# A change to a kernel

A Trainium2 kernel in Tile. Each change is traced through the code before it is run; then its result is given, and at the end why.

## The inputs

From the reference program:

~~~python
kernel_name = 'mk_sandwich_d1_jaxref_r4_b2c2d7'
_drawn_inputs = setup_inputs
def setup_inputs(seed: int=0):
    np.random.seed(seed)
    _w = jnp.asarray
    def _L0_attn_setup():
        import jax, jax.numpy as jnp
        import numpy as np
        import math
        B, T, D = (4, 1024, 512)
        H = 16
        HD = D // H
        L = 64
        K_TOP = 4
        key = jax.random.key(seed)
        ks = jax.random.split(key, 10)
        lim = 1.0 / math.sqrt(D)
        u = lambda k, shape: jax.random.uniform(k, shape, jnp.float32, -lim, lim)
        return {'hidden_states': jax.random.normal(ks[0], (B, T, D), jnp.float32), 'Wq': u(ks[1], (D, D)), 'bq': u(ks[2], (D,)), 'Wk': u(ks[3], (D, D)), 'bk': u(ks[4], (D,)), 'Wv': u(ks[5], (D, D)), 'bv': u(ks[6], (D,)), 'Wo': u(ks[7], (D, D)), 'bo': u(ks[8], (D,)), 'latent_keys': jax.random.normal(ks[9], (L, D), jnp.float32) * 0.1}
    _L0_attn_in = _L0_attn_setup()
    def _L0_ffn_setup():
        import jax, jax.numpy as jnp
        import numpy as np
        D_MODEL = 512
        D_EXPERT = 2048
        EPS = 1e-08
        def ternary_quant(w):
            scale = jnp.mean(jnp.abs(w)) + EPS
            q = jnp.clip(jnp.round(w / scale), -1.0, 1.0) * scale
            return w + jax.lax.stop_gradient(q - w)
        key = jax.random.key(seed)
        k_x, k_up, k_gate, k_down = jax.random.split(key, 4)
        std_in = 1.0 / np.sqrt(D_MODEL)
        std_exp = 1.0 / np.sqrt(D_EXPERT)
        return {'x': jax.random.normal(k_x, (4, 512, D_MODEL), dtype=jnp.float32), 'W_up': jax.random.normal(k_up, (D_EXPERT, D_MODEL), dtype=jnp.float32) * std_in, 'W_gate': jax.random.normal(k_gate, (D_EXPERT, D_MODEL), dtype=jnp.float32) * std_in, 'W_down': jax.random.normal(k_down, (D_MODEL, D_EXPERT), dtype=jnp.float32) * std_exp}
    _L0_ffn_in = _L0_ffn_setup()
    _d = {'L0_attn_hidden_states': _L0_attn_in['hidden_states'], 'L0_attn_Wq': _L0_attn_in['Wq'], 'L0_attn_bq': _L0_attn_in['bq'], 'L0_attn_Wk': _L0_attn_in['Wk'], 'L0_attn_bk': _L0_attn_in['bk'], 'L0_attn_Wv': _L0_attn_in['Wv'], 'L0_attn_bv': _L0_attn_in['bv'], 'L0_attn_Wo': _L0_attn_in['Wo'], 'L0_attn_bo': _L0_attn_in['bo'], 'L0_attn_latent_keys': _L0_attn_in['latent_keys'], 'L0_ffn_W_up': _L0_ffn_in['W_up'], 'L0_ffn_W_gate': _L0_ffn_in['W_gate'], 'L0_ffn_W_down': _L0_ffn_in['W_down']}
    _x0 = _d['L0_attn_hidden_states']
    _d['L0_attn_hidden_states'] = jax.random.normal(jax.random.fold_in(jax.random.key(seed), 1), (2, 2048, 512), dtype=_x0.dtype)
    del _x0
    return _d
def setup_inputs(seed=0):
    import zlib
    import numpy as np
    out = dict(_drawn_inputs(seed))
    spreads = {}
    factors = {'L0_attn_bq': 3.303}
    for name, (base, spread) in spreads.items():
        noise = np.random.default_rng([zlib.crc32(name.encode()), seed]).standard_normal(out[name].shape)
        drawn = base * np.exp(spread * noise) if base else spread * noise
        out[name] = jnp.asarray(drawn.astype(out[name].dtype))
    for name, factor in factors.items():
        out[name] = (out[name] * factor).astype(out[name].dtype)
    return out
~~~

## The kernel

This version passes the check below. Lines that stand in the diff are not repeated here, as marked.

~~~python
import math
from contextlib import ExitStack
import concourse.bass as bass
import concourse.tile as tile
from concourse import mybir
from concourse.masks import make_identity
from concourse._compat import with_exitstack
F32 = mybir.dt.float32
F32R = mybir.dt.float32r
AF = mybir.ActivationFunctionType
ALU = mybir.AluOpType
AX = mybir.AxisListType
P = 128
H = 16
HD = 32
L = 64
K_TOP = 4
LN_EPS = 1e-5
QUANT_EPS = 1e-8
MAGIC = 1.5 * 2.0**23
PAD = -3.0e38
TAKEN = -3.2e38
@with_exitstack
def latent_attention_ternary_glu(
    ctx: ExitStack,
    tc: tile.TileContext,
    x_in: bass.AP,
    wqT: bass.AP,
    wvT: bass.AP,
    woT: bass.AP,
    bqv: bass.AP,
    bo: bass.AP,
    latk: bass.AP,
    latv: bass.AP,
    wuT: bass.AP,
    wgT: bass.AP,
    wdT: bass.AP,
    out: bass.AP,
):
    nc = tc.nc
    NT, D = x_in.shape
    E = wuT.shape[1]
    DC = D // P
    EC = E // P
    TB = 512
    TT = TB // P
# ... lines 47 to 70 stand in the diff
    bqv_sb = wpool.tile([P, 2, DC], F32, name="bqv_sb")
    bo_sb = wpool.tile([P, D], F32, name="bo_sb")
    lk = wpool.tile([P, DC, 2 * L], F32, name="lk")
    lv = wpool.tile([P, H // 2, HP], F32, name="lv")
    nc.sync.dma_start(out=wq, in_=wqT.rearrange("(c p) n -> p c n", p=P))
    nc.sync.dma_start(out=lk, in_=latk)
    nc.sync.dma_start(out=bqv_sb, in_=bqv)
    nc.sync.dma_start(out=wv, in_=wvT.rearrange("(c p) n -> p c n", p=P))
# ... lines 79 to 104 stand in the diff
    nc.gpsimd.memset(ones, 1.0)
    minus_half = wpool.tile([P, TT], F32, name="minus_half")
    nc.gpsimd.memset(minus_half, -0.5)
    minus_magic = wpool.tile([P, 1], F32, name="minus_magic")
# ... lines 109 to 124 stand in the diff
        nc.vector.tensor_scalar(sc, total, 1.0 / (P * DC * CH), QUANT_EPS, ALU.mult, ALU.add)
# ... lines 126 to 196 stand in the diff
                    nc.tensor.matmul(
                        pls[pr][:, t * P : (t + 1) * P],
# ... lines 199 to 370 stand in the diff
    from concourse.bass_utils import run_bass_kernel_spmd
    a = {k.removeprefix("L0_attn_").removeprefix("L0_ffn_"): np.asarray(v) for k, v in inputs.items()}
    x = a["hidden_states"]
    B, T, D = x.shape
    lat = a["latent_keys"].reshape(L, H, HD)
    latk = np.zeros((P, D // P, 2 * L), lat.dtype)
    latv = np.zeros((P, H // 2, 2 * HD), lat.dtype)
    for h in range(H):
        c, j = divmod(h, P // HD)
        i = h % 2
        latk[j * HD : (j + 1) * HD, c, i * L : (i + 1) * L] = lat[:, h, :].T
        latv[i * L : (i + 1) * L, h // 2, i * HD : (i + 1) * HD] = lat[:, h, :]
    arrays = {
        "x": x.reshape(B * T, D),
        "wqT": a["Wq"].T,
        "wvT": a["Wv"].T,
        "woT": a["Wo"].T,
        "bqv": np.stack([a["bq"].reshape(-1, P).T, a["bv"].reshape(-1, P).T], axis=1),
        "bo": a["bo"].reshape(1, D),
        "latk": latk,
        "latv": latv,
        "wuT": a["W_up"].T,
        "wgT": a["W_gate"].T,
        "wdT": a["W_down"].T,
    }
    arrays = {f"in_{k}": np.ascontiguousarray(v) for k, v in arrays.items()}
    nc = bacc.Bacc("TRN2", target_bir_lowering=False, num_devices=1, dynamic_dma_scratch_size=1024)
    args = [
        nc.dram_tensor(k, v.shape, mybir.dt.from_np(v.dtype), kind="ExternalInput").ap()
        for k, v in arrays.items()
    ]
    args.append(nc.dram_tensor("out_x", (B * T, D), F32, kind="ExternalOutput").ap())
    with tile.TileContext(nc) as tc:
        latent_attention_ternary_glu(tc, *args)
    r = run_bass_kernel_spmd(nc, [arrays], core_ids=[0])
    return r.results[0]["out_x"].reshape(B, T, D)
~~~

## The check

Each version is built for the chip and then run in the instruction-level simulator with its race detector on. The run must end, and the outputs must be finite and agree with the reference within bounds. A version can fail by a data race, a semaphore race, a deadlock, NaN or inf, wrong values, a read of memory that it has not written, or a refusal by the build. The simulator fills memory that was never written with NaN and refuses most reads of bytes that still belong to an earlier tile. Tile gives a tile its slot at its first write; tiles of one tag take their slots in the order in which the code first writes them, while other ready work may be reordered; a deadlock over slots is found when the kernel is built. The race detector takes semaphore waits and drains, with what follows from them, as order. Queue order serves between TensorE's matmuls and transposes, except in the row-tile case below; on another engine it does not order a compute instruction's write after an earlier compute instruction's read, whatever the distance. It also counts as data races, when nothing orders them, two engines on one PSUM bank and 32-partition quadrant, reads included; two matmuls from different row tiles of one tiling mode into one bank and quadrant; and two Pool instructions in which different Q7 cores both read or both write the same 16 partitions, the cores being counted from each operand's start partition. A wait on an engine's compute instruction covers its earlier compute instructions. Most reads of SBUF or PSUM bytes last written under another tensor's name are refused, padding included.

## Change 1, to the kernel above

~~~diff
--- before.py
+++ after.py
@@ -47,24 +47,28 @@
     NB = NT // TB
     G = 2 * TT
     HP = P // 2
-    LW = L + K_TOP
     wpool = ctx.enter_context(tc.tile_pool(name="weights", bufs=1))
     work = ctx.enter_context(tc.tile_pool(name="work", bufs=2))
     small = ctx.enter_context(tc.tile_pool(name="small", bufs=4))
     ps_at = ctx.enter_context(tc.tile_pool(name="ps_at", bufs=2, space=bass.MemoryType.PSUM))
     ps_up = ctx.enter_context(tc.tile_pool(name="ps_up", bufs=1, space=bass.MemoryType.PSUM))
     ps_acc = ctx.enter_context(tc.tile_pool(name="ps_acc", bufs=TT, space=bass.MemoryType.PSUM))
+    ctx.enter_context(tc.manual_schedule())
     def at_psum(name):
         return ps_at.tile([P, 512], F32, tag="at", name=name)
+    def acc_psum(name):
+        return ps_acc.tile([P, D], F32, tag="acc", name=name)
+    def transposed(which, b, name, dtype):
+        return work.tile([P, DC, TB], dtype, tag=f"{which}{b % 2}", name=name, bufs=1)
+    x_tiles = {}
     def load_x(b):
-        tiles = []
+        x_tiles[b] = []
         for t in range(TT):
-            xt = work.tile([P, D], F32, tag="x", name=f"x_{b}_{t}", bufs=8)
+            xt = work.tile([P, D], F32, tag="x", name=f"x_{b}_{t}", bufs=3 * TT)
             r = b * TB + t * P
             nc.sync.dma_start(out=xt, in_=x_in[r : r + P, :])
-            tiles.append(xt)
-        return tiles
-    x_tiles = {0: load_x(0)}
+            x_tiles[b].append(xt)
+    load_x(0)
     wq = wpool.tile([P, DC, D], F32, name="wq")
     wv = wpool.tile([P, DC, D], F32, name="wv")
     wo = wpool.tile([P, DC, D], F32, name="wo")
@@ -79,26 +83,27 @@
     nc.sync.dma_start(out=lv, in_=latv)
     nc.sync.dma_start(out=bo_sb, in_=bo.to_broadcast([P, D]))
     CH = E
+    hT_0 = transposed("X", 0, "hT_0", F32)
+    attnT_0 = transposed("Y", 0, "attnT_0", F32)
     raw = {"u": [], "g": [], "d": []}
-    for c in range(DC):
-        w = wpool.tile([P, CH], F32, tag="chunk", name=f"raw_u_{c}", bufs=3 * DC)
-        nc.sync.dma_start(out=w, in_=wuT[c * P : (c + 1) * P, :])
-        raw["u"].append(w)
-    for c in range(DC):
-        w = wpool.tile([P, CH], F32, tag="chunk", name=f"raw_g_{c}", bufs=3 * DC)
-        nc.sync.dma_start(out=w, in_=wgT[c * P : (c + 1) * P, :])
-        raw["g"].append(w)
+    for n, src in (("u", wuT), ("g", wgT)):
+        for c in range(DC):
+            w = wpool.tile([P, CH], F32, tag="chunk", name=f"raw_{n}_{c}", bufs=3 * DC)
+            nc.sync.dma_start(out=w, in_=src[c * P : (c + 1) * P, :])
+            raw[n].append(w)
     nc.sync.dma_start(out=wo, in_=woT.rearrange("(c p) n -> p c n", p=P))
     for c in range(DC):
         if c < DC - 1:
             w = wpool.tile([P, CH], F32, tag="chunk", name=f"raw_d_{c}", bufs=3 * DC)
         else:
-            w = work.tile([P, CH], F32, tag="hT", name=f"raw_d_{c}", bufs=4)
+            w = work.tile([P, CH], F32, tag="X1", name=f"raw_d_{c}", bufs=1)
         nc.sync.dma_start(
             out=w.rearrange("p (c n) -> p c n", n=D),
             in_=wdT[c * E // 4 : (c + 1) * E // 4, :].rearrange("(c p) n -> p c n", p=P),
         )
         raw["d"].append(w)
+    junk = work.tile([P, CH], F32, tag="Y1", name="junk", bufs=1)
+    load_x(1)
     ident = wpool.tile([P, P], F32, name="ident")
     make_identity(nc, ident)
     ones = wpool.tile([P, P], F32, name="ones")
@@ -109,16 +114,13 @@
     nc.gpsimd.memset(minus_magic, -MAGIC)
     tern = {"u": [], "g": [], "d": []}
     scales = {}
-    def ternary(n):
-        chunks = raw[n]
-        part = small.tile([P, DC], F32, tag="wpart", name=f"part_{n}")
-        for c, w in enumerate(chunks):
-            nc.vector.tensor_reduce(
-                part[:, c : c + 1], w, AX.X, ALU.add, apply_absolute_value=True
-            )
-            yield
+    inverses = {}
+    sums = {n: wpool.tile([P, DC], F32, name=f"sums_{n}") for n in raw}
+    def sum_abs(n, c):
+        nc.scalar.activation(junk, raw[n][c], AF.Abs, accum_out=sums[n][:, c : c + 1])
+    def scale(n):
         tot = at_psum(f"tot_{n}")
-        nc.tensor.matmul(tot[:, :DC], lhsT=ones, rhs=part, start=True, stop=True)
+        nc.tensor.matmul(tot[:, :DC], lhsT=ones, rhs=sums[n], start=True, stop=True)
         total = small.tile([P, 1], F32, tag="wtotal", name=f"total_{n}")
         nc.vector.tensor_reduce(total, tot[:, :DC], AX.X, ALU.add)
         sc = wpool.tile([P, 1], F32, name=f"scale_{n}")
@@ -126,71 +128,82 @@
         scales[n] = sc
         inv = wpool.tile([P, 1], F32, name=f"inv_{n}")
         nc.vector.reciprocal(inv, sc)
-        for c, w in enumerate(chunks):
-            nc.vector.tensor_scalar(w, w, inv, MAGIC, ALU.mult, ALU.add)
-            q = wpool.tile([P, CH], F32R, tag="chunk", name=f"tern_{n}_{c}", bufs=3 * DC)
-            nc.scalar.activation(q, w, AF.Sign, bias=minus_magic)
-            tern[n].append(q)
-            yield
-    def ln_stats(srcs, name, scale=None):
-        n = len(srcs)
-        mv = small.tile([P, n, 2], F32, tag="mv", name=f"mv_{name}")
-        for i, s in enumerate(srcs):
-            st = small.tile([P, 6], F32, tag="st", name=f"st_{name}_{i}")
-            nc.vector.bn_stats(st, s)
-            nc.vector.bn_aggr(mv[:, i, :], st)
-        rs = small.tile([P, n], F32, tag="rs", name=f"rs_{name}")
-        square = 1.0 if scale is None else scale[1]
-        nc.gpsimd.tensor_scalar(rs, mv[:, :, 1], square, LN_EPS, ALU.mult, ALU.add)
-        nc.gpsimd.tensor_tensor(rs, rs, minus_half[:, :n], ALU.pow)
-        if scale is not None:
-            nc.gpsimd.tensor_scalar(rs, rs, scale[0], 0.0, ALU.mult, ALU.add)
-        return mv, rs
-    def ln_apply(dst, src, mv, rs, i):
-        nc.vector.tensor_scalar(
-            dst, src, mv[:, i, 0:1], rs[:, i : i + 1], ALU.subtract, ALU.mult
-        )
-    def ln_transposed(srcs, name, split):
-        mv, rs = ln_stats(srcs, name)
-        hT = work.tile([P, DC, TB], F32R if split else F32, tag="hT", name=f"hT_{name}", bufs=4)
-        lT = work.tile([P, DC, TB], F32R, tag="hT", name=f"lT_{name}", bufs=4) if split else None
-        for t in range(TT):
-            h = work.tile([P, D], F32, tag="row", name=f"h_{name}_{t}", bufs=3)
-            ln_apply(h, srcs[t], mv, rs, t)
-            pt = at_psum(f"pt_{name}_{t}")
-            for c in range(DC):
-                nc.tensor.transpose(pt[:, c * P : (c + 1) * P], h[:, c * P : (c + 1) * P], ident)
-            dst = hT[:, :, t * P : (t + 1) * P]
-            src = pt.rearrange("p (c k) -> p c k", k=P)
-            if split:
+        inverses[n] = inv
+    def rounded(n, c, engine):
+        w = raw[n][c]
+        engine.tensor_scalar(w, w, inverses[n], MAGIC, ALU.mult, ALU.add)
+    def sign(n, c):
+        q = wpool.tile([P, CH], F32R, tag="chunk", name=f"tern_{n}_{c}", bufs=3 * DC)
+        nc.scalar.activation(q, raw[n][c], AF.Sign, bias=minus_magic)
+        tern[n].append(q)
+    class Norm:
+        def __init__(self, name):
+            self.name = name
+            self.mv = small.tile([P, TT, 2], F32, tag="mv", name=f"mv_{name}")
+            self.rs = small.tile([P, TT], F32, tag="rs", name=f"rs_{name}")
+        def stats(self, t, src):
+            st = small.tile([P, 6], F32, tag="st", name=f"st_{self.name}_{t}")
+            nc.vector.bn_stats(st, src)
+            nc.vector.bn_aggr(self.mv[:, t, :], st)
+        def rstd(self, lo, hi, scale=None):
+            rs = self.rs[:, lo:hi]
+            square = 1.0 if scale is None else scale[1]
+            nc.gpsimd.tensor_scalar(rs, self.mv[:, lo:hi, 1], square, LN_EPS, ALU.mult, ALU.add)
+            nc.gpsimd.tensor_tensor(rs, rs, minus_half[:, : hi - lo], ALU.pow)
+            if scale is not None:
+                nc.gpsimd.tensor_scalar(rs, rs, scale[0], 0.0, ALU.mult, ALU.add)
+        def apply(self, dst, src, t):
+            nc.vector.tensor_scalar(
+                dst, src, self.mv[:, t, 0:1], self.rs[:, t : t + 1], ALU.subtract, ALU.mult
+            )
+    def row(name):
+        return work.tile([P, D], F32, tag="row", name=name, bufs=4)
+    def transpose_row(h, name):
+        pt = at_psum(f"pt_{name}")
+        for c in range(DC):
+            nc.tensor.transpose(pt[:, c * P : (c + 1) * P], h[:, c * P : (c + 1) * P], ident)
+        return pt.rearrange("p (c k) -> p c k", k=P)
+    class Attention:
+        def __init__(self, b, hT=None, attnT=None):
+            self.b = b
+            self.x = x_tiles[b]
+            self.hT = hT
+            self.attnT = attnT
+            self.norm_a = Norm(f"a{b}")
+            self.norm_o = Norm(f"o{b}")
+            self.norm_f = Norm(f"f{b}")
+            self.rows = {}
+            self.qT, self.w, self.top, self.m8, self.left, self.wT, self.pv = ({} for _ in range(7))
+            self.po = {}
+        def a_stats(self, t):
+            self.norm_a.stats(t, self.x[t])
+        def a_rstd(self, lo, hi):
+            self.norm_a.rstd(lo, hi)
+        def a_apply(self, t):
+            self.rows["a", t] = row(f"h_a{self.b}_{t}")
+            self.norm_a.apply(self.rows["a", t], self.x[t], t)
+        def a_trans(self, t, engine=None):
+            if self.hT is None:
+                self.hT = transposed("X", self.b, f"hT_{self.b}", F32)
+            src = transpose_row(self.rows.pop(("a", t)), f"a{self.b}_{t}")
+            dst = self.hT[:, :, t * P : (t + 1) * P]
+            if engine is nc.vector:
+                nc.vector.tensor_copy(dst, src)
+            else:
                 nc.scalar.copy(dst, src)
-                nc.vector.tensor_tensor(
-                    lT[:, :, t * P : (t + 1) * P], src, dst.bitcast(F32), ALU.subtract
-                )
-            elif t % 2 == 0:
-                nc.scalar.copy(dst, src)
-            else:
-                nc.vector.tensor_copy(dst, src)
-            if t % 2 == 1:
-                yield
-        return (hT, lT) if split else hT
-    h2T = {}
-    def attention(b):
-        x = x_tiles[b]
-        hT = yield from ln_transposed(x, f"a{b}", False)
-        attnT = work.tile([P, DC, TB], F32, tag="hT", name=f"attnT_{b}", bufs=4)
-        def logits(c):
-            nm = f"{b}_{c}"
+        def q(self, c):
+            nm = f"{self.b}_{c}"
             pq = at_psum(f"pq_{nm}")
             for k in range(DC):
                 nc.tensor.matmul(
-                    pq, lhsT=wq[:, k, c * P : (c + 1) * P], rhs=hT[:, k, :],
+                    pq, lhsT=wq[:, k, c * P : (c + 1) * P], rhs=self.hT[:, k, :],
                     start=(k == 0), stop=(k == DC - 1),
                 )
-            qT = work.tile([P, TB], F32, tag="qT", name=f"qT_{nm}", bufs=2)
-            nc.scalar.activation(qT, pq, AF.Identity, bias=bqv_sb[:, 0, c : c + 1])
-            ws = []
-            pls = [at_psum(f"pl_{nm}_{pr}") for pr in range(2)]
+            self.qT[c] = work.tile([P, TB], F32, tag="qT", name=f"qT_{nm}", bufs=2)
+            nc.scalar.activation(self.qT[c], pq, AF.Identity, bias=bqv_sb[:, 0, c : c + 1])
+        def l(self, c):
+            qT = self.qT.pop(c)
+            pls = [at_psum(f"pl_{self.b}_{c}_{pr}") for pr in range(2)]
             for t in range(TT):
                 for pr in range(2):
                     rows = slice(pr * HP, (pr + 1) * HP)
@@ -199,172 +212,381 @@
                         lhsT=qT[rows, t * P : (t + 1) * P], rhs=lk[rows, c, :],
                         start=True, stop=True, tile_position=(pr * HP, 0),
                     )
-            for hf, pl in enumerate(pls):
-                w = work.tile([P, G, LW], F32, tag="w", name=f"w_{nm}_{hf}", bufs=2)
-                left = work.tile([P, G, LW], F32, tag="left", name=f"left_{nm}_{hf}", bufs=1)
-                m8 = small.tile([P, G, 8], F32, tag="m8", name=f"m8_{nm}_{hf}")
-                ri = small.tile([P, G], F32, tag="ri", name=f"ri_{nm}_{hf}")
-                nc.gpsimd.memset(w[:, :, L:LW], PAD)
+            for pr in range(2):
+                i = 2 * c + pr
+                self.w[i] = work.tile([P, G, L], F32, tag="w", name=f"w_{self.b}_{i}", bufs=4)
                 nc.scalar.activation(
-                    w[:, :, 0:L], pl.rearrange("p (g l) -> p g l", l=L), AF.Copy,
+                    self.w[i], pls[pr].rearrange("p (g l) -> p g l", l=L), AF.Copy,
                     scale=1.0 / math.sqrt(HD),
                 )
-                for g in range(G):
-                    nc.vector.max(m8[:, g, :], w[:, g, 0:L])
-                nc.vector.memset(m8[:, :, K_TOP:8], PAD)
-                for g in range(G):
-                    nc.vector.match_replace(left[:, g, :], m8[:, g, :], w[:, g, :], TAKEN)
-                top = m8[:, :, 0:1]
-                nc.vector.tensor_tensor(
-                    w[:, :, 0:L], w[:, :, 0:L], top.to_broadcast([P, G, L]), ALU.subtract
-                )
-                nc.vector.tensor_tensor(
-                    w[:, :, L:LW], m8[:, :, 0:K_TOP], top.to_broadcast([P, G, K_TOP]),
-                    ALU.subtract,
-                )
-                nc.scalar.activation(w, w, AF.Exp)
-                nc.vector.tensor_reduce(ri, w[:, :, L:LW], AX.X, ALU.add)
-                nc.vector.reciprocal(ri, ri)
-                nc.vector.scalar_tensor_tensor(
-                    w[:, :, 0:L], left[:, :, 0:L], TAKEN, w[:, :, 0:L], ALU.is_equal, ALU.mult
-                )
-                pk = work.tile([P, G, L], F32, tag="pk", name=f"pk_{nm}_{hf}", bufs=4)
-                nc.vector.tensor_tensor(
-                    pk, w[:, :, 0:L],
-                    ri.rearrange("p (g o) -> p g o", o=1).to_broadcast([P, G, L]), ALU.mult,
-                )
-                ws.append(pk)
-            return ws
-        def values(c, ws):
-            nm = f"{b}_{c}"
-            wT = work.tile([P, 2, TB], F32, tag="wT", name=f"wT_{nm}", bufs=1)
+        def m(self, i):
+            m8 = small.tile([P, G, 8], F32, tag="m8", name=f"m8_{self.b}_{i}", bufs=2)
+            self.m8[i] = m8
+            for g in range(G):
+                nc.vector.max(m8[:, g, :], self.w[i][:, g, :])
+            nc.vector.memset(m8[:, :, K_TOP:8], PAD)
+        def r(self, i):
+            w, m8 = self.w[i], self.m8.pop(i)
+            left = work.tile([P, G, L], F32, tag="left", name=f"left_{self.b}_{i}", bufs=1)
+            self.left[i] = left
+            for g in range(G):
+                nc.vector.match_replace(left[:, g, :], m8[:, g, :], w[:, g, :], TAKEN)
+            best = m8[:, :, 0:1]
+            nc.vector.tensor_tensor(w, w, best.to_broadcast([P, G, L]), ALU.subtract)
+            self.top[i] = small.tile([P, G, K_TOP], F32, tag="top", name=f"top_{self.b}_{i}", bufs=2)
+            nc.vector.tensor_tensor(
+                self.top[i], m8[:, :, 0:K_TOP], best.to_broadcast([P, G, K_TOP]), ALU.subtract
+            )
+        def e(self, i):
+            nc.scalar.activation(self.top[i], self.top[i], AF.Exp)
+            nc.scalar.activation(self.w[i], self.w[i], AF.Exp)
+        def n(self, i):
+            w = self.w[i]
+            ri = small.tile([P, G], F32, tag="ri", name=f"ri_{self.b}_{i}")
+            nc.vector.tensor_reduce(ri, self.top.pop(i), AX.X, ALU.add)
+            nc.vector.reciprocal(ri, ri)
+            nc.vector.scalar_tensor_tensor(
+                w, self.left.pop(i), TAKEN, w, ALU.is_equal, ALU.mult
+            )
+            nc.vector.tensor_tensor(
+                w, w, ri.rearrange("p (g o) -> p g o", o=1).to_broadcast([P, G, L]), ALU.mult
+            )
+        def t(self, c):
+            nm = f"{self.b}_{c}"
+            self.wT[c] = work.tile([P, 2, TB], F32, tag="wT", name=f"wT_{nm}", bufs=1)
             for pr in range(2):
+                w = self.w.pop(2 * c + pr)
                 pw = at_psum(f"pw_{nm}_{pr}")
                 for t in range(TT):
                     nc.tensor.transpose(
-                        pw[:, t * P : (t + 1) * P], ws[pr][:, 2 * t : 2 * t + 2, :], ident
+                        pw[:, t * P : (t + 1) * P], w[:, 2 * t : 2 * t + 2, :], ident
                     )
-                if pr == 0:
-                    nc.scalar.copy(wT[:, pr, :], pw)
-                else:
-                    nc.vector.tensor_copy(wT[:, pr, :], pw)
-            pv = at_psum(f"pv_{nm}")
+                nc.scalar.copy(self.wT[c][:, pr, :], pw)
+        def v(self, c):
+            if self.attnT is None:
+                self.attnT = transposed("Y", self.b, f"attnT_{self.b}", F32)
+            self.pv[c] = at_psum(f"pv_{self.b}_{c}")
             for k in range(DC):
                 nc.tensor.matmul(
-                    pv, lhsT=wv[:, k, c * P : (c + 1) * P], rhs=hT[:, k, :],
+                    self.pv[c], lhsT=wv[:, k, c * P : (c + 1) * P], rhs=self.hT[:, k, :],
                     start=(k == 0), stop=False,
                 )
+        def y(self, c):
+            pv, wT = self.pv.pop(c), self.wT.pop(c)
             for pr in range(2):
                 nc.tensor.matmul(
                     pv[pr * HP : (pr + 1) * HP, :], lhsT=lv[:, 2 * c + pr, :], rhs=wT[:, pr, :],
                     start=False, stop=True, tile_position=(0, pr * HP),
                 )
-            nc.vector.tensor_scalar(
-                attnT[:, c, :], pv, bqv_sb[:, 1, c : c + 1], None, ALU.add
+            nc.scalar.activation(
+                self.attnT[:, c, :], pv, AF.Identity, bias=bqv_sb[:, 1, c : c + 1]
             )
-        ws = {0: logits(0)}
-        yield
-        for c in range(1, DC):
-            ws[c] = logits(c)
-            yield
-            values(c - 1, ws.pop(c - 1))
-            yield
-        yield
-        values(DC - 1, ws.pop(DC - 1))
-        yield
-        for hf in range(TT // 2):
-            os = []
-            for t in (2 * hf, 2 * hf + 1):
-                po = at_psum(f"po_{b}_{t}")
-                for c in range(DC):
+        def o(self, t, chunks=range(DC), psum=at_psum):
+            if t not in self.po:
+                self.po[t] = psum(f"po_{self.b}_{t}")
+            for c in chunks:
+                nc.tensor.matmul(
+                    self.po[t], lhsT=self.attnT[:, c, t * P : (t + 1) * P], rhs=wo[:, c, :],
+                    start=(c == 0), stop=(c == DC - 1),
+                )
+        def o_bias(self, t):
+            o = self.rows["o", t] = row(f"o_{self.b}_{t}")
+            nc.vector.tensor_tensor(o, self.po.pop(t), bo_sb, ALU.add)
+            self.norm_o.stats(t, o)
+        def o_rstd(self, lo, hi):
+            self.norm_o.rstd(lo, hi)
+        def o_apply(self, t, engine=nc.gpsimd):
+            o = self.rows.pop(("o", t))
+            self.norm_o.apply(o, o, t)
+            engine.tensor_tensor(self.x[t], self.x[t], o, ALU.add)
+        def f_stats(self, t):
+            self.norm_f.stats(t, self.x[t])
+        def f_rstd(self, lo, hi):
+            self.norm_f.rstd(lo, hi)
+        def f_apply(self, t):
+            self.rows["f", t] = row(f"h_f{self.b}_{t}")
+            self.norm_f.apply(self.rows["f", t], self.x[t], t)
+        def f_alloc(self):
+            self.hi = transposed("X", self.b, f"hT_f{self.b}", F32R)
+            self.lo = transposed("Y", self.b, f"lT_f{self.b}", F32R)
+        def f_trans(self, t):
+            src = transpose_row(self.rows.pop(("f", t)), f"f{self.b}_{t}")
+            dst = self.hi[:, :, t * P : (t + 1) * P]
+            nc.scalar.copy(dst, src)
+            nc.vector.tensor_tensor(
+                self.lo[:, :, t * P : (t + 1) * P], src, dst.bitcast(F32), ALU.subtract
+            )
+    class Experts:
+        def __init__(self, b, parts):
+            self.b = b
+            self.parts = parts
+            self.pu, self.pg, self.h, self.hid = {}, {}, {}, {}
+            self.norm = Norm(f"y{b}")
+        def up(self, n, e):
+            p = ps_up.tile([P, TB], F32, tag=n, name=f"p{n}_{self.b}_{e}")
+            for k in range(DC):
+                for i, part in enumerate(self.parts):
                     nc.tensor.matmul(
-                        po, lhsT=attnT[:, c, t * P : (t + 1) * P], rhs=wo[:, c, :],
-                        start=(c == 0), stop=(c == DC - 1),
+                        p, lhsT=tern[n][k][:, e * P : (e + 1) * P], rhs=part[:, k, :],
+                        start=(k == 0 and i == 0), stop=(k == DC - 1 and i == 1),
                     )
-                o = work.tile([P, D], F32, tag="row", name=f"o_{b}_{t}", bufs=3)
-                nc.vector.tensor_tensor(o, po, bo_sb, ALU.add)
-                os.append(o)
-            mv, rs = ln_stats(os, f"o{b}_{hf}")
-            for i, o in enumerate(os):
-                ln_apply(o, o, mv, rs, i)
-                xt = x[2 * hf + i]
-                nc.gpsimd.tensor_tensor(xt, xt, o, ALU.add)
-            yield
-        h2T[b] = yield from ln_transposed(x, f"f{b}", True)
-    def feed_forward(b, others):
-        parts = h2T.pop(b)
-        acc = [
-            ps_acc.tile([P, D], F32, tag="acc", name=f"acc_{b}_{t}") for t in range(TT)
-        ]
-        def down(e, hid):
+            (self.pu if n == "u" else self.pg)[e] = p
+        def tanh(self, e):
+            self.h[e] = work.tile([P, TB], F32, tag="hid", name=f"h_{self.b}_{e}", bufs=2)
+            nc.scalar.activation(self.h[e], self.pu[e], AF.Tanh, scale=half_u[0])
+        def silu(self, e):
+            nc.vector.scalar_tensor_tensor(
+                self.h[e], self.h[e], 1.0, self.pu.pop(e), ALU.add, ALU.mult
+            )
+        def gate(self, e):
+            nc.vector.tensor_tensor(self.h[e], self.h[e], self.pg.pop(e), ALU.mult)
+        def high(self, e):
+            hi = work.tile([P, TB], F32R, tag="hid_hi", name=f"hi_{self.b}_{e}", bufs=2)
+            nc.scalar.copy(hi, self.h[e])
+            self.hid[e] = [hi]
+        def low(self, e):
+            lo = work.tile([P, TB], F32R, tag="hid_lo", name=f"lo_{self.b}_{e}", bufs=2)
+            nc.vector.tensor_tensor(lo, self.h.pop(e), self.hid[e][0].bitcast(F32), ALU.subtract)
+            self.hid[e].append(lo)
+        def down(self, e):
+            if e == 0:
+                self.acc = [acc_psum(f"acc_{self.b}_{t}") for t in range(TT)]
             wd = tern["d"][e // DC][:, (e % DC) * D : (e % DC + 1) * D]
+            hid = self.hid.pop(e)
             for t in range(TT):
                 for i, part in enumerate(hid):
                     nc.tensor.matmul(
-                        acc[t], lhsT=part[:, t * P : (t + 1) * P], rhs=wd,
+                        self.acc[t], lhsT=part[:, t * P : (t + 1) * P], rhs=wd,
                         start=(e == 0 and i == 0), stop=(e == EC - 1 and i == 1),
                     )
-        before = None
-        for e in range(EC):
-            pu = ps_up.tile([P, TB], F32, tag="up", name=f"pu_{b}_{e}")
-            pg = ps_up.tile([P, TB], F32, tag="gate", name=f"pg_{b}_{e}")
-            for n, p in (("u", pu), ("g", pg)):
-                for k in range(DC):
-                    for i, part in enumerate(parts):
-                        nc.tensor.matmul(
-                            p, lhsT=tern[n][k][:, e * P : (e + 1) * P], rhs=part[:, k, :],
-                            start=(k == 0 and i == 0), stop=(k == DC - 1 and i == 1),
-                        )
-            h = work.tile([P, TB], F32, tag="hid", name=f"h_{b}_{e}", bufs=2)
-            hi = work.tile([P, TB], F32R, tag="hid_hi", name=f"hi_{b}_{e}", bufs=2)
-            lo = work.tile([P, TB], F32R, tag="hid_lo", name=f"lo_{b}_{e}", bufs=2)
-            nc.scalar.activation(h, pu, AF.Tanh, scale=half_u[0])
-            nc.vector.scalar_tensor_tensor(h, h, 1.0, pu, ALU.add, ALU.mult)
-            nc.vector.tensor_tensor(h, h, pg, ALU.mult)
-            nc.scalar.copy(hi, h)
-            nc.vector.tensor_tensor(lo, h, hi.bitcast(F32), ALU.subtract)
-            if before is not None:
-                down(*before)
-            before = (e, (hi, lo))
-            next(others, None)
-        down(*before)
-        x = x_tiles.pop(b)
-        mv, rs = ln_stats(acc, f"y{b}", out_scale)
-        for t in range(TT):
-            y = work.tile([P, D], F32, tag="row", name=f"y_{b}_{t}", bufs=3)
-            ln_apply(y, acc[t], mv, rs, t)
-            nc.gpsimd.tensor_tensor(x[t], x[t], y, ALU.add)
-            r = b * TB + t * P
-            nc.sync.dma_start(out=out[r : r + P, :], in_=x[t])
+        def y_stats(self, t):
+            self.norm.stats(t, self.acc[t])
+        def y_rstd(self, lo, hi):
+            self.norm.rstd(lo, hi, out_scale)
+        def y_out(self, t, engine=nc.gpsimd):
+            x = x_tiles[self.b][t]
+            y = row(f"y_{self.b}_{t}")
+            self.norm.apply(y, self.acc[t], t)
+            engine.tensor_tensor(x, x, y, ALU.add)
+            r = self.b * TB + t * P
+            nc.sync.dma_start(out=out[r : r + P, :], in_=x)
     half_u = []
     out_scale = []
-    def prepare():
-        yield from ternary("u")
-        half = wpool.tile([P, 1], F32, name="half_u")
-        nc.vector.tensor_scalar_mul(half, scales["u"], 0.5)
-        half_u.append(half)
-        yield from ternary("g")
-        yield from ternary("d")
-        first = wpool.tile([P, 1], F32, name="out_scale")
-        square = wpool.tile([P, 1], F32, name="out_square")
-        nc.vector.tensor_scalar(first, half, scales["g"], scales["d"], ALU.mult, ALU.mult)
-        nc.vector.tensor_tensor(square, first, first, ALU.mult)
-        out_scale.extend((first, square))
-    prep = prepare()
-    for _ in attention(0):
-        for _ in range(2):
-            next(prep, None)
-    for _ in prep:
-        pass
+    A = Attention(0, hT_0, attnT_0)
+    for t in range(TT):
+        A.a_stats(t)
+        if t % 2:
+            A.a_rstd(t - 1, t + 1)
+    for t in range(TT):
+        A.a_apply(t)
+        A.a_trans(t, nc.vector if t % 2 else nc.scalar)
+    A.q(0)
+    sum_abs("u", 0)
+    A.l(0)
+    sum_abs("u", 1)
+    A.q(1)
+    A.m(0)
+    A.r(0)
+    A.e(0)
+    sum_abs("u", 2)
+    sum_abs("u", 3)
+    for i in range(8):
+        c = i // 2
+        if i < 7:
+            A.m(i + 1)
+        A.n(i)
+        if i < 7:
+            A.r(i + 1)
+            A.e(i + 1)
+        if i % 2 == 0:
+            if c < DC - 1:
+                A.l(c + 1)
+        else:
+            A.t(c)
+            if c + 2 < DC:
+                A.q(c + 2)
+            A.v(c)
+            A.y(c)
+            for t in range(TT):
+                A.o(t, [c], acc_psum)
+        if i == 0:
+            scale("u")
+            half = wpool.tile([P, 1], F32, name="half_u")
+            nc.vector.tensor_scalar_mul(half, scales["u"], 0.5)
+            half_u.append(half)
+            for k in range(DC):
+                rounded("u", k, nc.gpsimd)
+        elif i == 1:
+            sum_abs("g", 0)
+            sum_abs("g", 1)
+        elif i == 2:
+            sign("u", 0)
+            sum_abs("g", 2)
+        elif i == 3:
+            sum_abs("g", 3)
+            sign("u", 1)
+            scale("g")
+            for k in range(DC):
+                rounded("g", k, nc.gpsimd)
+        elif i == 4:
+            sign("u", 2)
+            sign("u", 3)
+        elif i == 5:
+            sign("g", 0)
+            sign("g", 1)
+        elif i == 6:
+            sign("g", 2)
+            sum_abs("d", 0)
+        else:
+            sign("g", 3)
+            sum_abs("d", 1)
+            sum_abs("d", 2)
+            sum_abs("d", 3)
+    nxt = Attention(1)
+    A.o_bias(0)
+    A.o_bias(1)
+    A.o_rstd(0, 2)
+    A.o_bias(2)
+    A.o_bias(3)
+    A.o_rstd(2, 4)
+    for t in range(TT):
+        nxt.a_stats(t)
+    nxt.a_rstd(0, 4)
+    for t in range(TT):
+        A.o_apply(t, nc.vector if t % 2 else nc.gpsimd)
+    for t in range(TT):
+        A.f_stats(t)
+        if t % 2:
+            A.f_rstd(t - 1, t + 1)
+    A.f_alloc()
+    for t in range(TT):
+        A.f_apply(t)
+    for t in range(TT):
+        A.f_trans(t)
+    scale("d")
+    first = wpool.tile([P, 1], F32, name="out_scale")
+    square = wpool.tile([P, 1], F32, name="out_square")
+    nc.vector.tensor_scalar(first, half, scales["g"], scales["d"], ALU.mult, ALU.mult)
+    nc.vector.tensor_tensor(square, first, first, ALU.mult)
+    out_scale.extend((first, square))
+    for k in range(DC):
+        rounded("d", k, nc.gpsimd)
+    def pieces(A, after):
+        at = {(e, k): [] for e in range(EC) for k in range(4)}
+        def put(e, k, f, *args):
+            at[e, k].append(lambda: f(*args))
+        put(0, 0, A.a_apply, 0)
+        put(0, 0, A.a_apply, 1)
+        put(0, 1, A.a_trans, 0)
+        put(0, 1, A.a_trans, 1)
+        put(0, 1, A.a_apply, 2)
+        put(0, 1, A.a_apply, 3)
+        put(0, 2, A.a_trans, 2)
+        put(0, 2, A.a_trans, 3)
+        put(1, 0, A.q, 0)
+        put(1, 1, A.l, 0)
+        put(2, 0, A.q, 1)
+        put(2, 2, A.l, 1)
+        put(3, 0, A.q, 2)
+        put(4, 0, A.q, 3)
+        put(5, 1, A.l, 2)
+        put(7, 1, A.l, 3)
+        for i in range(8):
+            put(2 + i, 0, A.m, i)
+            put(2 + i, 2, A.r, i)
+            put(3 + i, 3, A.e, i)
+            put(3 + i, 1, A.n, i)
+        for c in range(DC):
+            put(4 + 2 * c, 2, A.t, c)
+            put(5 + 2 * c, 0, A.v, c)
+            put(5 + 2 * c, 0, A.y, c)
+        put(11, 1, A.o, 0)
+        put(11, 2, A.o, 1)
+        put(11, 2, A.o_bias, 0)
+        put(12, 0, A.o, 2)
+        put(12, 0, A.o_bias, 1)
+        put(12, 0, A.o_rstd, 0, 2)
+        put(12, 1, A.o, 3)
+        put(12, 1, A.o_bias, 2)
+        put(12, 2, A.o_apply, 0)
+        put(12, 2, A.o_apply, 1)
+        put(12, 2, A.o_bias, 3)
+        put(12, 2, A.o_rstd, 2, 4)
+        put(13, 0, A.o_apply, 2)
+        put(13, 0, A.o_apply, 3)
+        put(13, 1, A.f_stats, 0)
+        put(13, 1, A.f_stats, 1)
+        put(13, 1, A.f_rstd, 0, 2)
+        put(13, 2, A.f_stats, 2)
+        put(13, 2, A.f_stats, 3)
+        put(13, 2, A.f_rstd, 2, 4)
+        put(14, 0, A.f_apply, 0)
+        put(14, 0, A.f_apply, 1)
+        put(14, 1, A.f_alloc)
+        put(14, 1, A.f_trans, 0)
+        put(14, 1, A.f_trans, 1)
+        put(14, 1, A.f_apply, 2)
+        put(14, 1, A.f_apply, 3)
+        put(15, 0, A.f_trans, 2)
+        put(15, 0, A.f_trans, 3)
+        if after is not None:
+            put(14, 2, after.a_stats, 0)
+            put(14, 2, after.a_stats, 1)
+            put(15, 1, after.a_stats, 2)
+            put(15, 1, after.a_stats, 3)
+            put(15, 1, after.a_rstd, 0, 4)
+        return at
+    prev = None
     for b in range(NB):
-        if b + 1 < NB:
-            x_tiles[b + 1] = load_x(b + 1)
-            others = attention(b + 1)
-        else:
-            others = iter(())
-        feed_forward(b, others)
-        for _ in others:
-            pass
+        if b > 0:
+            A, nxt = nxt, after
+        after = None
+        F = Experts(b, (A.hi, A.lo))
+        at = {}
+        for e in range(EC):
+            if e == 4 and b + 2 < NB:
+                load_x(b + 2)
+            if e == 4:
+                after = Attention(b + 2) if b + 2 < NB else None
+                if b + 1 < NB:
+                    later = pieces(nxt, after)
+                    at.update({k: v for k, v in later.items() if k[0] >= 4})
+            elif e == 0 and b + 1 < NB:
+                at.update({k: v for k, v in pieces(nxt, None).items() if k[0] < 4})
+            def do(k):
+                for f in at.get((e, k), ()):
+                    f()
+            F.up("u", e)
+            do(3)
+            F.tanh(e)
+            do(0)
+            F.silu(e)
+            F.up("g", e)
+            do(1)
+            F.gate(e)
+            F.high(e)
+            if e > 0:
+                F.down(e - 1)
+            elif prev is not None:
+                prev.down(EC - 1)
+            if b == 0 and e < 4:
+                sign("d", e)
+            do(2)
+            if e == 0 and prev is not None:
+                for t in range(TT):
+                    prev.y_stats(t)
+                prev.y_rstd(0, TT)
+            if e == 1 and prev is not None:
+                for t in range(TT):
+                    prev.y_out(t)
+            F.low(e)
+        prev = F
+    prev.down(EC - 1)
+    for t in range(TT):
+        prev.y_stats(t)
+        prev.y_rstd(t, t + 1)
+    for t in range(TT):
+        prev.y_out(t, nc.vector if t % 2 else nc.gpsimd)
 def kernel(**inputs):
     import numpy as np
     import concourse.bacc as bacc
~~~

### Trace

1. The hunks in order.
- Pools: `LW` goes, `tc.manual_schedule()` is entered, `acc_psum` and `transposed` (tags X0, X1, Y0, Y1, `bufs=1`) appear, and tag x grows to 12 slots.
- Weights: `raw_d_3` moves to tag X1, `junk` takes Y1, and `load_x(1)` is issued early.
- Quantisation: split into `sum_abs` (ScalarE with `accum_out`), `scale`, `rounded` (Pool) and `sign` (ScalarE).
- Norm, Attention and Experts: functions and generators become classes. The w tile loses its PAD columns, `top` is new, and po of block 0 uses the acc banks.
- Driver: an explicit order, with `pieces` inserted into expert steps, and y work of a block done in the next block.

2. PSUM. `at` has 2 banks, tags u and g have 1 each, and acc has 4: 8 in all. Are four open po groups safe? Each po_t owns a 2 KiB bank and `start=(c == 0)` clears only that bank, so partial sums survive across c. The row-tiled logits write `pls[0]` from row tile 0 and `pls[1]` from row tile 64, which are separate banks. In `y`, pv partitions 0-63 and 64-127 are column tiles following full-array matmuls that set the bits, so `start=False` adds. This closes.

3. SBUF bytes per partition.
- Weights: wq, wv and wo 24576; bo, lk and lv 6144; chunk 12 x 8192 = 98304; ident and ones 1024; tiny tiles at 32 bytes each about 480. Sum 130528.
- Work: x 24576; X and Y 32768; row 8192; qT 4096; w 8192; left 2048; wT 4096; hid, hid_hi and hid_lo 12288. Sum 96256.
- Small: mv, rs, st, wtotal and ri 128 each = 640; m8 512; top 256. Sum 1408.
The total is 228192. The Trainium skill's SBUF page gives 224 KiB active, 229376 bytes, and the code sets the scratch to 1024, leaving at most 228352. It fits, narrowly.

4. Top-k without PAD. `m8` columns 4 to 7 are set to PAD = -3.0e38, and `match_replace` seeks them in w. Are they found? No logit has that value, so nothing extra is replaced. `left` equals TAKEN at the four picked places only. `top` holds the four values minus the best, and after Exp their sum gives `ri`. w is masked by `is_equal` and scaled. The arithmetic is unchanged.

5. Operand legality. Pool takes `tensor_scalar` and `tensor_tensor` on SBUF only: raw chunks, mv, rs, x and rows. PSUM is read by ScalarE and VectorE only. `sum_abs` writes `junk` under its own name. `silu` and `gate` have one PSUM input each. Nothing illegal appears.

6. Attention slots in block 0. w has 4 slots: `l(0)` takes w0 and w1, `l(1)` at i=0 takes w2 and w3, and `l(2)` at i=2 needs w0, which `t(0)` freed at i=1. `l(3)` at i=4 follows `t(1)` at i=3. `left` is freed by `n(i)` before `r(i+1)`. qT: q2 at i=1 follows `l(0)`, and q3 at i=3 follows `l(1)` at i=0. All close.

7. The same in `pieces`, where a step runs do(3), do(0), do(1), do(2). r(i) is at (2+i,2), e(i) at (3+i,3), n(i) at (3+i,1), and t(c) at (4+2c,2) after n(2c+1) at (4+2c,1). `l(2)` at step 5 follows `t(0)` at step 4, and `l(3)` at step 7 follows `t(1)` at step 6. po: `o(2)` at (12,0) follows `o_bias(0)` at (11,2), and `o(3)` follows `o_bias(1)`. Rows never exceed four. These close.

8. acc across blocks. At e=1 of block b, `F.down(0)` first writes four acc tiles, while `prev.y_out` reads the older four later in the code. Can TensorE wait for that? VectorE reaches the applies after `F.gate(1)`, which needs `up("u", 1)` and `up("g", 1)`, both issued before `down(0)`. No cycle arises between engine queues, though the release stands after the allocation in the code.

9. Tag X1, one slot. Its first tiles in order are raw_d_3, hT_1, hT_f1. raw_d_3 is read last by `sign("d", 3)`, placed by `if b == 0 and e < 4: sign("d", e)` at b=0, e=3. Where is hT_1 first written? `pieces(nxt, None)` is merged at b=0, e=0, and `put(0, 1, A.a_trans, 0)` runs in do(1) of that step. There `self.hT` is None, so `transposed("X", 1, ...)` gives tag X1, and `nc.scalar.copy(dst, src)` writes it. The write therefore precedes the last read of raw_d_3 by three steps.

10. Can the copy and the sign meet? Both are ScalarE instructions. The copy needs the slot, the slot needs `sign("d", 3)` complete, and the sign stands behind the copy in code order. The Trainium skill's tensor-engine page describes ScalarE's queue as strict FIFO. With code order kept, ScalarE waits at the copy for ever, and `q(0)` at e=1 waits too. Only hoisting the sign over the copy would escape. Its inputs would allow that: `rounded("d", 3)` precedes the loop, and the chunk slots for tern_d are freed by earlier signs. But `ctx.enter_context(tc.manual_schedule())` is added by this change and, by its name, fixes the order as written.

11. The other parity tags. `junk` in Y1 is last written by `sum_abs("d", 3)` before the loop, and attnT_1 starts at (5,0). hT_2 in X0 starts at b=1, e=0, after the last `up` reads hi of block 0. hT_f1 at (14,1) follows `v(3)` at (11,0). Only raw_d_3 is out of order.

12. Weighing. Values, banks and space hold, the last narrowly. The first fault met is the one slot of X1, requested by ScalarE before ScalarE's own releasing read. If the written order is kept, a slot deadlock found at build is certain. The remaining doubt is whether the scheduler still reorders in that mode. The forecast is a deadlock.

Verdict before the run: it deadlocks (chance of passing: 33 in 100).

### Result

The version deadlocked.

~~~text
DeadlockException: Deadlock detected!
Tile hT_1_823 (needed by I-829, InstTensorCopy from kernel.py::193) is waiting for a slot of tag 'X1' of pool 'work' (bufs=1); all of that tag's slots are held by raw_d_3_121.
Tile pt_a1_2_845 (needed by I-846, InstMatmult from kernel.py::164) is waiting for a slot of tag 'at' of pool 'ps_at' (bufs=2); all of that tag's slots are held by pt_a1_0_824, pt_a1_1_830.
If the tiles on a line above must be live at the same time, raise bufs= for their tag or give some of them another tag.
  line 625, in kernel: with tile.TileContext(nc) as tc:
~~~

## Trying a fix

Steps 9 and 10 found this fault: raw_d_3_121 holds the one X1 slot that hT_1_823 needs at I-829, the first transpose copy. The second line follows from it: pt_a1_0_824 keeps its bank, so with pt_a1_1_830 it blocks pt_a1_2_845.

~~~diff
--- before.py
+++ after.py
@@ -97,5 +97,5 @@
             w = wpool.tile([P, CH], F32, tag="chunk", name=f"raw_d_{c}", bufs=3 * DC)
         else:
-            w = work.tile([P, CH], F32, tag="X1", name=f"raw_d_{c}", bufs=1)
+            w = work.tile([P, CH], F32, tag="Y1", name=f"raw_d_{c}", bufs=1)
         nc.sync.dma_start(
             out=w.rearrange("p (c n) -> p c n", n=D),
@@ -103,5 +103,5 @@
         )
         raw["d"].append(w)
-    junk = work.tile([P, CH], F32, tag="Y1", name="junk", bufs=1)
+    junk = work.tile([P, CH], F32, tag="X1", name="junk", bufs=1)
     load_x(1)
     ident = wpool.tile([P, P], F32, name="ident")
~~~

The tags are exchanged. junk leaves X1 at the last sum_abs before the expert loop, so hT_1 can start at e=0. raw_d_3 leaves Y1 at sign("d", 3) in e=3, before attnT_1 starts at e=5. Both tiles take 8192 bytes per partition, so the total is unchanged. The recounted slots close; the remaining risk is a later fault that the deadlock hid, chiefly the acc tiles shared by down(0) and the y_out calls behind it. Chance of passing: 82 in 100.

The patched version passed the check.

The run confirms that swapping the tags closes both waits and that no later fault was hidden, `acc` included; the patched version was not run on a chip. The patch cures the fault, and its slot waits follow ScalarE's code order: `hT_1` after the last `sum_abs`, and `attnT_1` after `sign("d", 3)`. All four signs of `d` stay inside the expert loop and the byte total is unchanged, so no part of the change is given up. Emitting those signs before the loop is another place to mend, which no run tested.

## Why change 1 failed

The deciding rule, from the stated slot rule and the message, is that a tile's first write needs a slot whose holder's last access can be ordered before it. That `manual_schedule()` keeps code order is likely, from its name and this result. Before the change, `prep` had emitted every sign before `feed_forward`, and tag hT had four slots.

On a chip. The build stops while the instructions are being ordered, so no program exists and nothing reaches a chip.

The trace in hindsight. Steps 9 and 10 decided it. Step 10 rested on a guess, that `manual_schedule` "by its name, fixes the order as written"; the result supports it. The open doubt of step 12, whether the scheduler would still reorder, is settled for this build. The `acc` order in step 8, where `F.down(0)` stands before `prev.y_out`, is also in the patched version, which passed, so it closes no cycle under this check. The pass also shows that the tiles of step 3 fit, since the patch leaves the total unchanged; it does not confirm the exact sum.

To carry over. When a rewrite under a manual schedule parks a tile in a slot that a later tile needs, place its last access and the later tile's first write by loop step and by engine. If that access must come after the write, by code order on the same engine or through other instructions that wait for the write, the slot deadlocks.
